# A change to a kernel

A Trainium2 kernel in Tile for eight cores. Each change is traced through the code before it is run; then its result is given, and at the end why.

## The reference

~~~python
import numpy as np
import jax
import jax.numpy as jnp
def _softmax(x, axis=-1):
    return jax.nn.softmax(x, axis=axis)
def _gelu(x):
    return jax.nn.gelu(x, approximate=True)
def _silu(x):
    return jax.nn.silu(x)
def _sigmoid(x):
    return jax.nn.sigmoid(x)
def _layernorm(x, axis=-1, eps=1e-05):
    m = jnp.mean(x, axis=axis, keepdims=True)
    v = jnp.var(x, axis=axis, keepdims=True)
    return (x - m) / jnp.sqrt(v + eps)
def _scatter_add(tgt, idx, src, axis=0):
    return tgt.at[idx].add(src)
def _segment_sum(src, seg, n):
    return jax.ops.segment_sum(src, seg, n)
kernel_name = 'mk_metaformer_d1_conv_nchw512_r4_9f839a'
def setup_float32(seed: int=0):
    np.random.seed(seed)
    _w = jnp.asarray
    def _rec_inputs():
        import jax
        import jax.numpy as jnp
        _gk = jax.random.key(0)
        x = -0.0003957 + 1 * jax.random.normal(jax.random.fold_in(_gk, 1), (8, 128, 56, 56), jnp.float32)
        return x
    x = _rec_inputs()
    def _L0_conv_setup():
        import jax, jax.numpy as jnp
        import numpy as np
        KSZ = 7
        HEADS = 16
        DIM = 128
        key = jax.random.key(0)
        k0, k1, k2, k3 = jax.random.split(key, 4)
        B, C, H, W = (8, DIM, 56, 56)
        x = jax.random.normal(k0, (B, C, H, W), jnp.float32)
        qkv_w = jax.random.normal(k1, (3 * C, C), jnp.float32) * 0.02
        rpb = jax.random.normal(k2, (HEADS, 2 * KSZ - 1, 2 * KSZ - 1), jnp.float32) * 0.02
        proj_w = jax.random.normal(k3, (C, C), jnp.float32) * 0.02
        proj_b = jnp.zeros((C,), jnp.float32)
        return {'x': x, 'qkv_w': qkv_w, 'rpb': rpb, 'proj_w': proj_w, 'proj_b': proj_b}
    _L0_conv_all = _L0_conv_setup()
    _L0_conv_in = {k: v for k, v in _L0_conv_all.items() if k in ('qkv_w', 'rpb', 'proj_w', 'proj_b')}
    del _L0_conv_all
    def _L0_ffn_setup():
        import jax, jax.numpy as jnp
        import numpy as np
        TOP_K = 2
        key = jax.random.key(0)
        ks = jax.random.split(key, 6)
        B, T, C, E, H = (4, 1024, 128, 8, 512)
        x = jax.random.normal(ks[0], (B, T, C), dtype=jnp.float32)
        W_router = jax.random.normal(ks[1], (C, E), dtype=jnp.float32) * 0.02
        W1 = jax.random.normal(ks[2], (E, C, H), dtype=jnp.float32) * 0.02
        b1 = jnp.zeros((E, H), dtype=jnp.float32)
        W2 = jax.random.normal(ks[3], (E, H, C), dtype=jnp.float32) * 0.02
        b2 = jnp.zeros((E, C), dtype=jnp.float32)
        return {'x': x, 'W_router': W_router, 'W1': W1, 'b1': b1, 'W2': W2, 'b2': b2}
    _L0_ffn_all = _L0_ffn_setup()
    _L0_ffn_in = {k: v for k, v in _L0_ffn_all.items() if k in ('W_router', 'W1', 'b1', 'W2', 'b2')}
    del _L0_ffn_all
    return {'x': x, 'L0_conv_qkv_w': _L0_conv_in['qkv_w'], 'L0_conv_rpb': _L0_conv_in['rpb'], 'L0_conv_proj_w': _L0_conv_in['proj_w'], 'L0_conv_proj_b': _L0_conv_in['proj_b'], 'L0_ffn_W_router': _L0_ffn_in['W_router'], 'L0_ffn_W1': _L0_ffn_in['W1'], 'L0_ffn_b1': _L0_ffn_in['b1'], 'L0_ffn_W2': _L0_ffn_in['W2'], 'L0_ffn_b2': _L0_ffn_in['b2']}
def reference_float32(x, L0_conv_qkv_w, L0_conv_rpb, L0_conv_proj_w, L0_conv_proj_b, L0_ffn_W_router, L0_ffn_W1, L0_ffn_b1, L0_ffn_W2, L0_ffn_b2):
    import jax
    import jax.numpy as jnp
    def _L0_conv_ref(x, qkv_w, rpb, proj_w, proj_b):
        import jax, jax.numpy as jnp
        import numpy as np
        KSZ = 7
        HEADS = 16
        DIM = 128
        B, C, H, W = x.shape
        h, d = (HEADS, C // HEADS)
        scale = d ** (-0.5)
        r = KSZ // 2
        xf = x.transpose(0, 2, 3, 1)
        qkv = (xf @ qkv_w.T).reshape(B, H, W, 3, h, d).transpose(3, 0, 4, 1, 2, 5)
        q, k, v = (qkv[0] * scale, qkv[1], qkv[2])
        si = jnp.clip(jnp.arange(H) - r, 0, H - KSZ)
        sj = jnp.clip(jnp.arange(W) - r, 0, W - KSZ)
        ii = jnp.arange(H)
        jj = jnp.arange(W)
        logits = []
        for a in range(KSZ):
            ka = jnp.take(k, si + a, axis=2)
            bias_i = rpb[:, si + a - ii + (KSZ - 1)]
            for c in range(KSZ):
                kac = jnp.take(ka, sj + c, axis=3)
                bj = sj + c - jj + (KSZ - 1)
                l = jnp.einsum('bhijd,bhijd->bhij', q, kac) + bias_i[:, :, bj][None]
                logits.append(l)
        logits = jnp.stack(logits, axis=-1)
        attn = jax.nn.softmax(logits, axis=-1)
        out = jnp.zeros_like(q)
        t = 0
        for a in range(KSZ):
            va = jnp.take(v, si + a, axis=2)
            for c in range(KSZ):
                vac = jnp.take(va, sj + c, axis=3)
                out = out + attn[..., t, None] * vac
                t += 1
        out = out.transpose(0, 2, 3, 1, 4).reshape(B, H, W, C)
        y = out @ proj_w.T + proj_b
        return y.transpose(0, 3, 1, 2)
    def _L0_ffn_ref(x, W_router, W1, b1, W2, b2):
        import jax, jax.numpy as jnp
        import numpy as np
        TOP_K = 2
        B, T, C = x.shape
        E = W_router.shape[1]
        x_flat = x.reshape(B * T, C)
        logits = x_flat @ W_router
        probs = jax.nn.softmax(logits, axis=-1)
        topk_p, topk_i = jax.lax.top_k(probs, TOP_K)
        topk_p = topk_p / topk_p.sum(axis=-1, keepdims=True)
        combine = (jax.nn.one_hot(topk_i, E, dtype=x_flat.dtype) * topk_p[..., None]).sum(axis=1)
        out = jnp.zeros_like(x_flat)
        for e in range(E):
            h = jax.nn.relu(x_flat @ W1[e] + b1[e])
            y = h @ W2[e] + b2[e]
            out = out + combine[:, e:e + 1] * y
        return out.reshape(B, T, C)
    def _gn(v, G=32, eps=1e-05):
        B_, C_, H_, W_ = v.shape
        g = v.reshape(B_, G, C_ // G, H_, W_)
        m = jnp.mean(g, axis=(2, 3, 4), keepdims=True)
        s = jnp.var(g, axis=(2, 3, 4), keepdims=True)
        return ((g - m) / jnp.sqrt(s + eps)).reshape(v.shape)
    def _ln_c(v, eps=1e-06):
        m = jnp.mean(v, axis=1, keepdims=True)
        s = jnp.var(v, axis=1, keepdims=True)
        return (v - m) / jnp.sqrt(s + eps)
    def _ln_t(v, eps=1e-05):
        m = jnp.mean(v, axis=-1, keepdims=True)
        s = jnp.var(v, axis=-1, keepdims=True)
        return (v - m) / jnp.sqrt(s + eps)
    def _to_tokens(v):
        B_, C_, H_, W_ = v.shape
        return v.reshape(B_, C_, H_ * W_).transpose(0, 2, 1)
    def _from_tokens(t, like):
        B_, C_, H_, W_ = like.shape
        return t.transpose(0, 2, 1).reshape(B_, C_, H_, W_)
    x = x + _L0_conv_ref(_ln_c(x), L0_conv_qkv_w, L0_conv_rpb, L0_conv_proj_w, L0_conv_proj_b)
    t = _to_tokens(x)
    t = t + _L0_ffn_ref(_ln_t(t), L0_ffn_W_router, L0_ffn_W1, L0_ffn_b1, L0_ffn_W2, L0_ffn_b2)
    x = _from_tokens(t, x)
    return x
_drawn_inputs = setup_float32
def setup_float32(seed=0):
    import zlib
    import numpy as np
    out = dict(_drawn_inputs(seed))
    spreads = {'L0_conv_proj_b': (0.0, 0.1), 'L0_ffn_b1': (0.0, 0.376), 'L0_ffn_b2': (0.0, 0.1)}
    factors = {'L0_conv_qkv_w': 5.569, 'L0_conv_rpb': 8.0, 'L0_conv_proj_w': 5.564}
    for name, (base, spread) in spreads.items():
        noise = np.random.default_rng([zlib.crc32(name.encode()), seed]).standard_normal(out[name].shape)
        drawn = base * np.exp(spread * noise) if base else spread * noise
        out[name] = jnp.asarray(drawn.astype(out[name].dtype))
    for name, factor in factors.items():
        out[name] = (out[name] * factor).astype(out[name].dtype)
    return out
def setup_inputs():
    return {k: jnp.asarray(v).astype(jnp.bfloat16) for k, v in setup_float32(0).items()}
def reference(**inputs):
    out = reference_float32(**{k: v.astype(jnp.float32) for k, v in inputs.items()})
    return jax.tree.map(lambda v: v.astype(jnp.bfloat16), out)
~~~

## The kernel

This version passes the check below.

~~~python
import contextlib
import numpy as np
import ml_dtypes
from concourse import mybir
import concourse.bass as bass
from collections import deque
BF = mybir.dt.bfloat16
F32 = mybir.dt.float32
AF = mybir.ActivationFunctionType
ALU = mybir.AluOpType
AX = mybir.AxisListType
STARTS = [5 * i for i in range(10)]
QR = [(0, 8)] + [(5 * i + 3, 5 * i + 8) for i in range(1, 9)] + [(48, 56)]
QW = [(0, 8), (3, 8), (3, 11)]
def ctype(i):
    return 0 if i == 0 else (2 if i == 9 else 1)
def input_shard_spec():
    return {"x": (("core_a", "core_b", "hbm"), None, None, None)}
KCOLS = {}
def consts(nc):
    parts = []
    def put(name, m):
        m = m.reshape(128, -1)
        off = sum(p.shape[1] for p in parts)
        KCOLS[name] = (off, m.shape[1])
        parts.append(m.astype(np.float32))
    put("ident", np.eye(128))
    put("cen", np.eye(128) - 1.0 / 128)
    put("ones", np.full((128, 1), 1.0 / 128))
    e4 = np.zeros((128, 4, 32))
    for h in range(4):
        e4[:, h, 8 * h:8 * h + 8] = 1
    put("e4", e4)
    drop = np.eye(128)
    drop[127, :] = -1
    drop[:, 127] = 0
    put("drop", drop)
    mk = np.zeros((11, 11, 11, 11))
    for q in range(11):
        s = min(max(q - 3, 0), 4)
        for r in range(11):
            t = min(max(r - 3, 0), 4)
            mk[s:s + 7, t:t + 7, q, r] = 1
    put("mk", np.concatenate([mk.reshape(121, 121), np.zeros((7, 121))], 0))
    b16 = np.zeros((128, 16))
    b16[np.arange(128), np.arange(128) // 8] = 1
    put("b16", b16)
    put("one1", np.ones((128, 128)))
    big = np.concatenate(parts, 1)
    f = np.zeros((128, 20), np.float32)
    for p in range(128):
        f[p, (p % 32) // 8] = 8 ** -0.5
    f[:, 8] = 1e-6
    f[:, 9] = 1e-5
    f[:127, 10] = 1
    f[127, 11] = 1
    f[:, 12:20] = 8 - np.arange(8)
    return nc.inline_tensor(big.astype(ml_dtypes.bfloat16), "k_big"), nc.inline_tensor(f, "k_f")
SEC_MID = [[0, 1, 2], [3, 4, 5, 6], [7, 8, 9]]
NRM_MID = [2, 1]
SEC_EDGE = [[0, 1], [2, 3, 4], [5, 6, 7], [8, 9]]
NRM_EDGE = [2, 2]
GUARD = 32.0
def runs(sec):
    out = []
    for b in sec:
        if out and ctype(out[-1][0]) == ctype(b):
            out[-1].append(b)
        else:
            out.append([b])
    return out
def width(b):
    return QR[b][1] - QR[b][0]
def kernel(tc, ins, outs):
    nc = tc.nc
    x_d, wqkv_d, rpb_d = ins["x"], ins["L0_conv_qkv_w"], ins["L0_conv_rpb"]
    wp_d, pb_d = ins["L0_conv_proj_w"], ins["L0_conv_proj_b"]
    wr_d, w1_d, b1_d = ins["L0_ffn_W_router"], ins["L0_ffn_W1"], ins["L0_ffn_b1"]
    w2_d, b2_d = ins["L0_ffn_W2"], ins["L0_ffn_b2"]
    out_d = outs[0]
    kbig, kf_d = consts(nc)
    NCH, CH = 7, 448
    stk = contextlib.ExitStack()
    with stk:
        per = stk.enter_context(tc.sbuf_pool(name="per", bufs=1))
        wk = stk.enter_context(tc.sbuf_pool(name="wk", bufs=2))
        evp = stk.enter_context(tc.sbuf_pool(name="ev", bufs=3))
        wk1 = stk.enter_context(tc.sbuf_pool(name="wk1", bufs=1))
        ptp = stk.enter_context(tc.sbuf_pool(name="pt", bufs=4))
        bigp = stk.enter_context(tc.psum_pool(name="big", bufs=2))
        odp = stk.enter_context(tc.psum_pool(name="od", bufs=1))
        pyp = stk.enter_context(tc.psum_pool(name="py", bufs=1))
        msp = stk.enter_context(tc.psum_pool(name="ms", bufs=2))
        nc.scalar.preload_act_table_set("natural_log_exp_and_others")
        xb = per.tile([128, 3136], BF, name="xb")
        xv = x_d[0].rearrange("c h w -> c (h w)")
        kb = per.tile([128, kbig.shape[1]], BF, name="kb")
        kf = per.tile([128, 20], F32, name="kf")
        wraw = per.tile([128, 4, 128], BF, name="wraw")
        PADF, PADB, RW = 128, 192, 2776
        rscr = nc.dram_tensor("rpb_scr", [1, PADF + 2704 + PADB], BF)
        nc.sync.dma_start(out=rscr[:, PADF:PADF + 2704], in_=rpb_d[:, :, :].rearrange("(o h) a b -> o (h a b)", o=1))
        zpad = per.tile([1, PADB], BF, name="zpad")
        nc.vector.memset(zpad[:], 0.0)
        nc.scalar.dma_start(out=rscr[:, 0:PADF], in_=zpad[:, 0:PADF])
        nc.scalar.dma_start(out=rscr[:, PADF + 2704:], in_=zpad[:])
        nc.sync.dma_start(out=xb[:, 0:896], in_=xv[:, 0:896])
        nc.scalar.dma_start(out=kb[:], in_=kbig[:, :])
        nc.sync.dma_start(out=wraw[:, 0:3, :], in_=wqkv_d[:, :].rearrange("(t o) i -> o t i", t=3))
        nc.scalar.dma_start(out=wraw[:, 3, :], in_=wp_d[:, :])
        rpt = per.tile([16, 169], BF, name="rpt")
        nc.sync.dma_start(out=rpt[:], in_=rpb_d[:, :, :].rearrange("h a b -> h (a b)"))
        nc.scalar.dma_start(out=kf[:], in_=kf_d[:, :])
        pb = per.tile([128, 1], BF, name="pb")
        with nc.allow_non_contiguous_dma("small"):
            nc.sync.dma_start(out=pb[:], in_=pb_d[:].rearrange("(p o) -> p o", o=1))
        pbf = per.tile([128, 1], F32, name="pbf")
        nc.gpsimd.tensor_copy(pbf[:], pb[:])
        rsh = per.tile([128, RW], BF, name="rsh")
        for ky in range(11):
            src = rscr[:, PADF - 72 + 13 * ky:PADF - 72 + 13 * ky + RW]
            src = bass.AP(tensor=src.tensor, offset=src.offset, ap=[[1, 11], [1, RW]])
            (nc.sync, nc.scalar)[ky % 2].dma_start(out=rsh[11 * ky:11 * ky + 11, :], in_=src)
        nc.sync.dma_start(out=xb[:, 896:1792], in_=xv[:, 896:1792])
        nc.sync.dma_start(out=xb[:, 1792:3136], in_=xv[:, 1792:3136])
        def K(name):
            o, n = KCOLS[name]
            return kb[:, o:o + n]
        ident, cen, ones, drop, b16, one1 = K("ident"), K("cen"), K("ones"), K("drop"), K("b16"), K("one1")
        e4 = K("e4").rearrange("p (h c) -> p h c", h=4)
        mk = K("mk")
        w1 = per.tile([128, 8, 512], BF, name="w1")
        w127 = [evp.tile([128, 8, CH], BF, name="ev")[:].rearrange("p a b -> p (a b)")[:, 0:2048].rearrange("p (e h) -> p e h", e=4) for _ in range(2)]
        w2 = per.tile([128, 8, 4, 128], BF, name="w2")
        nc.sync.dma_start(out=w1[:], in_=w1_d[:, :, :].rearrange("e c h -> c e h"))
        s = w1_d[0, 127:128, :]
        for k in range(2):
            nc.sync.dma_start(out=w127[k], in_=bass.AP(tensor=s.tensor, offset=s.offset + k * 4 * 128 * 512, ap=[[0, 128], [128 * 512, 4], [1, 512]]))
        for e in range(8):
            nc.sync.dma_start(out=w2[:, e], in_=w2_d[e].rearrange("(t p) c -> p t c", p=128))
        b2 = per.tile([8, 128], BF, name="b2")
        nc.sync.dma_start(out=b2[:], in_=b2_d[:, :])
        wrr = per.tile([128, 8], BF, name="wrr")
        nc.sync.dma_start(out=wrr[:], in_=wr_d[:, :])
        vps = [per.tile([128, 10, 4, 128], BF, name=f"vp{i}") for i in range(2)]
        for v in vps:
            nc.gpsimd.memset(v[:], 0.0)
        wT = per.tile([128, 4, 128], BF, name="wT")
        wm = wk.tile([128, 3, 1], F32, name="wm")
        wc = wk.tile([128, 4, 128], BF, name="wc")
        nc.vector.tensor_reduce(wm[:], wraw[:, 0:3, :], axis=AX.X, op=ALU.add)
        nc.vector.tensor_scalar(wm[:], wm[:], -1.0 / 128, None, op0=ALU.mult)
        nc.vector.tensor_tensor(wc[:, 0:3], wraw[:, 0:3, :], wm[:].to_broadcast([128, 3, 128]), op=ALU.add)
        nc.vector.tensor_copy(wc[:, 3, :].rearrange("p (j h d) -> p h j d", h=4, j=4), wraw[:, 3, :].rearrange("p (h j d) -> p h j d", h=4, j=4))
        tp = msp.tile([128, 4, 128], BF, name="ms")
        for t in range(4):
            nc.tensor.transpose(tp[:, t], wc[:, t, :], ident)
        nc.scalar.copy(wT[:], tp[:])
        def rstd_a(src, c0, n):
            T = 4 * n
            s = slice(c0 * CH, (c0 + n) * CH)
            sq = wk1.tile([128, 2 * CH], BF, name="sq")
            nc.vector.tensor_mul(sq[:, 0:n * CH], src[:, s], src[:, s])
            st = msp.tile([128, T, 2], F32, name="ms")
            for t in range(T):
                u = c0 * CH + 112 * t
                nc.tensor.matmul(st[0:112, t, 0:1], src[:, u:u + 112], ones, start=True, stop=True)
                nc.tensor.matmul(st[0:112, t, 1:2], sq[:, 112 * t:112 * t + 112], ones, start=True, stop=True)
            return st
        def rstd_b(st, n, ei):
            T = 4 * n
            P = slice(0, 112)
            sv = wk.tile([128, 12, 2], F32, name="sv")
            v = wk.tile([128, 12], F32, name="var")
            rs = wk.tile([128, 12], F32, name="rs")
            hi = wk.tile([128, 2, 12], BF, name="hi")
            nc.vector.tensor_copy(sv[P, 0:T], st[P])
            nc.vector.tensor_mul(v[P, 0:T], sv[P, 0:T, 0], sv[P, 0:T, 0])
            nc.vector.tensor_sub(v[P, 0:T], sv[P, 0:T, 1], v[P, 0:T])
            nc.vector.tensor_scalar(v[P, 0:T], v[P, 0:T], 0.0, None, op0=ALU.max)
            nc.scalar.activation(v[P, 0:T], v[P, 0:T], AF.Ln, bias=kf[P, 8 + ei:9 + ei])
            nc.scalar.activation(rs[P, 0:T], v[P, 0:T], AF.Exp, scale=-0.5)
            nc.vector.tensor_copy(hi[P, 0, 0:T], rs[P, 0:T])
            nc.vector.tensor_sub(hi[P, 1, 0:T], rs[P, 0:T], hi[P, 0, 0:T])
            return hi
        def rstd_c(hi, src, dst, c, cl):
            rb = msp.tile([128, CH], F32, name="ms")
            for t in range(4):
                for k in range(2):
                    nc.tensor.matmul(rb[:, 112 * t:112 * t + 112], hi[0:112, k, 4 * cl + t:4 * cl + t + 1].to_broadcast([112, 128]),
                                     ident[0:112, 0:112], start=k == 0, stop=k == 1)
            nc.vector.tensor_mul(dst, src[:, c * CH:c * CH + CH], rb[:])
        x1 = per.tile([128, 3136], BF, name="x1")
        kts = per.tile([128, 10, 616], BF, name="kts")
        xns = per.tile([128, 10, 616], BF, name="xns")
        qbd = per.tile([128, 4, 3136], BF, name="qbd")
        rmx = [per.tile([128, 2], F32, name=f"rmx{i}") for i in range(4)]
        safe = [per.tile([128, 1], F32, name=f"safe{i}") for i in range(4)]
        fl = [per.tile([1, 1], F32, name=f"fl{i}") for i in range(4)]
        rok = per.tile([1, 1], F32, name="rok")
        GR = [(0, 2), (2, 2), (4, 2), (6, 1)]
        def pre_qk(c, sqs, cl, xn):
            s = slice(c * CH, c * CH + CH)
            xs = slice(cl * CH, cl * CH + CH)
            ps = bigp.tile([128, 2, 512], F32, name="big")
            for t in range(2):
                nc.tensor.matmul(ps[:, t, 0:CH], wT[:, t, :], xn[:, xs], start=True, stop=True)
            qt = wk.tile([128, CH], BF, name="qt")
            nc.scalar.copy(qt[:], ps[:, 0, 0:CH])
            a = xn[:, cl * CH:cl * CH + 1]
            src = bass.AP(tensor=a.tensor, offset=a.offset, ap=[list(a.ap[0]), [5, 10], [56, 8], [1, 11]])
            nc.vector.tensor_copy(xns[:, :, 88 * c:88 * c + 88].rearrange("p b (r x) -> p b r x", r=8), src)
            a = ps[:, 1, 0:1]
            src = bass.AP(tensor=a.tensor, offset=a.offset, ap=[list(a.ap[0]), [5, 10], [56, 8], [1, 11]])
            nc.scalar.copy(kts[:, :, 88 * c:88 * c + 88].rearrange("p b (r x) -> p b r x", r=8), src)
            for h in range(4):
                nc.vector.tensor_scalar(qbd[:, h, s], qt[:], kf[:, h:h + 1], None, op0=ALU.mult)
            nc.scalar.activation(sqs[:, 1, cl * CH:cl * CH + CH], ps[:, 1, 0:CH], AF.Square)
            nc.gpsimd.tensor_mul(sqs[:, 0, cl * CH:cl * CH + CH], qt[:], qt[:])
        def guard(g, sqs):
            n = GR[g][1]
            P = slice(0, 112)
            nm = msp.tile([128, 2, 8, 16], F32, name="ms")
            for t in range(4 * n):
                for k in range(2):
                    nc.tensor.matmul(nm[P, k, t, :], sqs[:, k, 112 * t:112 * t + 112], b16, start=True, stop=True)
            nc.vector.tensor_reduce(rmx[g][P], nm[P, :, 0:4 * n, :].rearrange("p k t h -> p k (t h)"), axis=AX.X, op=ALU.max)
            if g:
                nc.vector.tensor_max(rmx[g][P], rmx[g][P], rmx[g - 1][P])
            rb = wk.tile([128, 2], BF, name="rmb")
            nc.vector.tensor_copy(rb[P], rmx[g][P])
            tr = msp.tile([1, 2, 112], F32, name="ms")
            for k in range(2):
                nc.tensor.matmul(tr[:, k, :], rb[P, k:k + 1], ident[P, 0:112], start=True, stop=True)
            m2 = wk.tile([1, 2], F32, name="gm2")
            nc.vector.tensor_reduce(m2[:], tr[:], axis=AX.X, op=ALU.max)
            pr = wk.tile([1, 1], F32, name="gpr")
            nc.vector.tensor_mul(pr[:], m2[:, 0:1], m2[:, 1:2])
            nc.vector.tensor_scalar(fl[g][:], pr[:], 8.0 * GUARD * GUARD, rok[:, 0:1], op0=ALU.is_le, op1=ALU.mult)
            fb = wk.tile([1, 1], BF, name="gfb")
            nc.vector.tensor_copy(fb[:], fl[g][:])
            bc = msp.tile([128, 1], F32, name="ms")
            nc.tensor.matmul(bc[:], one1[0:1, :], fb[:], start=True, stop=True)
            nc.vector.tensor_copy(safe[g][:], bc[:])
        def bias_guard():
            rm = wk.tile([16, 1], F32, name="rm")
            nc.vector.tensor_reduce(rm[:], rpt[:], axis=AX.X, op=ALU.max, apply_absolute_value=True)
            rb = wk.tile([16, 1], BF, name="rmb2")
            nc.vector.tensor_copy(rb[:], rm[:])
            tr = msp.tile([1, 16], F32, name="ms")
            nc.tensor.matmul(tr[:], rb[:], ident[0:16, 0:16], start=True, stop=True)
            nc.vector.tensor_reduce(rok[:], tr[:], axis=AX.X, op=ALU.max)
            nc.vector.tensor_scalar(rok[:], rok[:], 8.0, None, op0=ALU.is_le)
        tabs = {}
        for a in range(3):
            for b in range(3):
                tabs[a, b] = per.tile([128, 16, (QW[a][1] - QW[a][0]) * (QW[b][1] - QW[b][0])], BF, name=f"tab{a}{b}")
        def table(a, b, eng):
            (y0, y1), (x0, x1_) = QW[a], QW[b]
            ny, nx = y1 - y0, x1_ - x0
            base = 72 + (6 - y0) * 13 + (6 - x0)
            s = rsh[0:121, base:base + 1]
            src = bass.AP(tensor=s.tensor, offset=s.offset, ap=[list(s.ap[0]), [169, 16], [-13, ny], [-1, nx]])
            m = mk[0:121, 11 * y0 + x0:11 * y0 + x0 + 1]
            m = bass.AP(tensor=m.tensor, offset=m.offset, ap=[list(m.ap[0]), [0, 16], [11, ny], [1, nx]])
            eng.tensor_mul(tabs[a, b][0:121].rearrange("p h (y x) -> p h y x", y=ny), src, m)
        aux, faux = deque(), deque()
        done = set()
        def add(fn, tag=None, q=aux):
            q.append((fn, tag))
        def pump(q=aux, n=1):
            for _ in range(n):
                if q:
                    fn, tag = q.popleft()
                    fn()
                    done.add(tag)
        def require(tag):
            while tag not in done:
                pump()
        def add_pre(g):
            c0, n = GR[g]
            S = {}
            def a():
                S["st"] = rstd_a(xb, c0, n)
            def b():
                S["hi"] = rstd_b(S["st"], n, 0)
                S["xn"] = wk.tile([128, 2 * CH], BF, name="xn")
                S["sqs"] = wk.tile([128, 2, 2 * CH], BF, name="sqs")
            add(a)
            add(b)
            for c in range(c0, c0 + n):
                add(lambda c=c: rstd_c(S["hi"], xb, S["xn"][:, (c - c0) * CH:(c - c0) * CH + CH], c, c - c0))
            for c in range(c0, c0 + n):
                add(lambda c=c: pre_qk(c, S["sqs"], c - c0, S["xn"]))
            add(lambda: guard(g, S["sqs"]), ("pre", g))
        qb4 = qbd[:].rearrange("p h (r c) -> p h r c", r=56)
        cur = {}
        def vproj(br, i0, n):
            r0 = STARTS[br]
            vp = vps[br % 2]
            ps = msp.tile([128, 4, 128], F32, name="ms")
            for i in range(n):
                nc.tensor.matmul(ps[0:121, i, :], xns[:, i0 + i, 11 * r0:11 * r0 + 121], wT[:, 2, :], start=True, stop=True)
            o = vp[0:121, i0, 0, 0:8]
            o = bass.AP(tensor=o.tensor, offset=o.offset, ap=[list(o.ap[0]), [512, n], [136, 4], [32, 4], [1, 8]])
            (nc.scalar.copy if i0 == 4 else nc.vector.tensor_copy)(o, ps[0:121, 0:n, :].rearrange("p i (h j d) -> p i h j d", h=4, j=4))
        def add_v(br):
            for i0, n in ((0, 4), (4, 4), (8, 2)):
                add(lambda i0=i0, n=n: vproj(br, i0, n), ("v", br) if i0 == 8 else None)
        def qk(br, sec, pr):
            r0, (qa, qb_) = STARTS[br], QR[br]
            nr = qb_ - qa
            lg = bigp.tile([128, 2, 512], F32, name="big")
            o = 0
            for b in sec:
                n, ca = 4 * nr * width(b), QR[b][0]
                for ti in range(2):
                    t = 32 * (2 * pr + ti)
                    nc.tensor.matmul(lg[0:121, ti, o:o + n], kts[t:t + 32, b, 11 * r0:11 * r0 + 121],
                                     qb4[t:t + 32, :, qa:qb_, ca:ca + width(b)], start=True, stop=True, tile_position=(t, 0))
                o += n
            P = ptp.tile([128, 2, 512], BF, name="P")
            g = (r0 + 10) // 16
            nc.scalar.activation(P[0:121, :, 0:o], lg[0:121, :, 0:o], AF.Exp, scale=safe[g][0:121, 0:1])
            o = 0
            for rn in runs(sec):
                nb, n = len(rn), 4 * nr * width(rn[0])
                pv = P[0:121, :, o:o + nb * n].rearrange("p t (i c) -> p t i c", i=nb)
                tb = tabs[ctype(br), ctype(rn[0])][0:121, 8 * pr:8 * pr + 8, :]
                nc.vector.tensor_mul(pv, pv, tb.rearrange("p (t o h) q -> p t o (h q)", t=2, o=1).to_broadcast([121, 2, nb, n]))
                o += nb * n
            return P
        def av(br, sec, pr, P, OD, off, last):
            nr = QR[br][1] - QR[br][0]
            vp = vps[br % 2]
            o, oo = 0, off
            for b in sec:
                nq = nr * width(b)
                for ti in range(2):
                    hl = 2 * pr + ti
                    for j in range(4):
                        nc.tensor.matmul(OD[32 * j:32 * j + 32, 0, oo:oo + nq], vp[0:121, b, hl, 32 * j:32 * j + 32],
                                         P[0:121, ti, o + j * nq:o + j * nq + nq], start=oo == 0 and hl == 0, stop=False, tile_position=(0, 32 * j))
                o += 4 * nq
                oo += nq
            o, oo = 0, off
            rs = runs(sec)
            for rn in rs:
                nb, nq = len(rn), nr * width(rn[0])
                for ti in range(2):
                    hl = 2 * pr + ti
                    pv = P[0:121, ti, o:o + nb * 4 * nq].rearrange("p (b j q) -> p b j q", b=nb, j=4)
                    for j in range(4):
                        nc.tensor.matmul(OD[32 * j:32 * j + 32, 1, oo:oo + nb * nq].rearrange("p (b q) -> p b q", b=nb), e4[0:121, hl, :],
                                         pv[:, :, j, :], start=False, stop=last and rn is rs[-1] and ti == 1, tile_position=(0, 32 * j))
                o += nb * 4 * nq
                oo += nb * nq
            return oo
        def norm(br, blks, OD, N):
            qa, qb_ = QR[br]
            nr = qb_ - qa
            rd = wk.tile([128, 224], F32, name="rd")
            nc.scalar.activation(rd[:, 0:N], OD[:, 1, 0:N], AF.Ln)
            nc.scalar.activation(rd[:, 0:N], rd[:, 0:N], AF.Exp, scale=-1.0)
            at = wk.tile([128, 224], BF, name="at")
            off, u0 = 0, 0
            for rn in runs(blks):
                k, w = len(rn), width(rn[0])
                ov = at[:, 0:N].rearrange("p (y x) -> p y x", y=nr)[:, :, u0:u0 + k * w].rearrange("p y (k x) -> p k y x", k=k)
                sl = slice(off, off + nr * k * w)
                nc.vector.tensor_mul(ov, OD[:, 0, sl].rearrange("p (k y x) -> p k y x", k=k, y=nr),
                                     rd[:, sl].rearrange("p (k y x) -> p k y x", k=k, y=nr))
                off, u0 = sl.stop, u0 + k * w
            x0 = QR[blks[0]][0]
            def fin():
                pr = msp.tile([128, 224], F32, name="ms")
                nc.tensor.matmul(pr[:, 0:N], wT[:, 3, :], at[:, 0:N], start=True, stop=True)
                def img(t):
                    return t[:].rearrange("p (r c) -> p r c", r=56)[:, qa:qb_, x0:x0 + u0]
                nc.vector.scalar_tensor_tensor(img(x1), pr[:, 0:N].rearrange("p (y x) -> p y x", y=nr), pbf[:, 0:1],
                                               img(xb), op0=ALU.add, op1=ALU.add)
            return fin
        units = []
        for br in range(10):
            edge = br in (0, 9)
            secs, nrm = (SEC_EDGE, NRM_EDGE) if edge else (SEC_MID, NRM_MID)
            i = 0
            for k in nrm:
                blks = sum(secs[i:i + k], [])
                for m in range(k):
                    for pr in range(2):
                        units.append((br, secs[i + m], pr, m == 0 and pr == 0, m == k - 1 and pr == 1, blks))
                i += k
        wr = per.tile([128, 8], BF, name="wr")
        cscr = nc.dram_tensor("c_scr", [NCH, 8, CH], BF)
        ffnq = deque()
        def wprep():
            ps = msp.tile([128, 8], F32, name="ms")
            nc.tensor.matmul(ps[:], drop, wrr[:], start=True, stop=True)
            nc.vector.tensor_copy(wr[:], ps[:])
        def top2(rl, cb):
            P = slice(0, 112)
            B = [112, 4, 8]
            l, k1, k2, l2 = [wk.tile([128, 4, 8], F32, name=n) for n in ("l", "k1", "k2", "l2")]
            m1, m2, mm, d, c1 = [wk.tile([128, 4, 1], F32, name=n) for n in ("m1", "m2", "mm", "d", "c1")]
            pri = kf[P, 12:20].rearrange("p (o e) -> p o e", o=1).to_broadcast(B)
            def first(k, v, m):
                nc.vector.tensor_reduce(m[P], v[P], axis=AX.X, op=ALU.max)
                nc.vector.tensor_tensor(k[P], v[P], m[P].to_broadcast(B), op=ALU.is_equal)
                nc.vector.tensor_mul(k[P], k[P], pri)
                nc.vector.tensor_reduce(mm[P], k[P], axis=AX.X, op=ALU.max)
                nc.vector.tensor_tensor(k[P], k[P], mm[P].to_broadcast(B), op=ALU.is_equal)
            nc.vector.tensor_copy(l[P], rl[P])
            first(k1, l, m1)
            nc.vector.scalar_tensor_tensor(l2[P], k1[P], -1e30, l[P], op0=ALU.mult, op1=ALU.add)
            first(k2, l2, m2)
            nc.vector.tensor_sub(d[P], m2[P], m1[P])
            nc.scalar.activation(d[P], d[P], AF.Exp)
            nc.vector.tensor_scalar(c1[P], d[P], 1.0, None, op0=ALU.add)
            nc.vector.reciprocal(c1[P], c1[P])
            nc.vector.tensor_mul(d[P], d[P], c1[P])
            nc.vector.tensor_mul(k1[P], k1[P], c1[P].to_broadcast(B))
            nc.vector.tensor_mul(k2[P], k2[P], d[P].to_broadcast(B))
            nc.vector.tensor_add(cb[P], k1[P], k2[P])
        def add_ffn(c):
            S = {}
            s = slice(c * CH, c * CH + CH)
            def p1():
                S["st"] = rstd_a(x1, c, 1)
            def p2():
                S["hi"] = rstd_b(S["st"], 1, 1)
            def p3():
                S["xr"] = wk.tile([128, CH], BF, name="xr")
                rstd_c(S["hi"], x1, S["xr"][:], c, 0)
            def p4():
                ps = msp.tile([128, CH], F32, name="ms")
                nc.tensor.matmul(ps[:], cen, S["xr"][:], start=True, stop=True)
                S["xl"] = wk.tile([128, CH], BF, name="xl")
                nc.scalar.activation(S["xl"][:], ps[:], AF.Identity, scale=kf[:, 10:11], bias=kf[:, 11:12])
            def p5():
                rl = msp.tile([128, 4, 8], F32, name="ms")
                for t in range(4):
                    nc.tensor.matmul(rl[0:112, t, :], S["xl"][:, 112 * t:112 * t + 112], wr[:], start=True, stop=True)
                S["cb"] = wk.tile([128, 4, 8], BF, name="cb")
                top2(rl, S["cb"])
            def p6():
                tp = msp.tile([8, CH], BF, name="ms")
                for t in range(4):
                    nc.tensor.transpose(tp[:, 112 * t:112 * t + 112], S["cb"][0:112, t, :], ident[0:112, 0:112])
                S["cT"] = wk.tile([8, CH], BF, name="cT")
                nc.vector.tensor_copy(S["cT"][:], tp[:])
                nc.sync.dma_start(out=cscr[c], in_=S["cT"][:])
                S["ce"] = wk1.tile([128, 8, CH], BF, name="ce")
                S["xe"] = wk.tile([128, 8, CH], BF, name="xe")
                a = cscr[c, 0:1, :]
                for h in range(2):
                    nc.sync.dma_start(out=S["ce"][:, 4 * h:4 * h + 4], in_=bass.AP(tensor=a.tensor, offset=a.offset + 4 * h * CH, ap=[[0, 128], [CH, 4], [1, CH]]))
            for p in (p1, p2, p3, p4, p5, p6):
                add(p, None, faux)
            def mkxe(e):
                nc.gpsimd.tensor_mul(S["xe"][:, e:e + 2], S["xl"][:].rearrange("p (o n) -> p o n", o=1).to_broadcast([128, 2, CH]), S["ce"][:, e:e + 2])
            def ready():
                for e in range(0, 8, 2):
                    mkxe(e)
            add(ready, None, faux)
            for _ in range(3):
                add(lambda: None, None, faux)
            add(lambda: None, ("ffn", c), faux)
            class Step:
                def __init__(self, e):
                    self.e = e
                def f1a(self):
                    e = self.e
                    ph = bigp.tile([128, 2, 512], F32, name="big")
                    for t in range(2):
                        nc.tensor.matmul(ph[:, t, 0:CH], w1[:, e, 128 * t:128 * t + 128], S["xe"][:, e], start=True, stop=True)
                    self.h0 = wk.tile([128, 2, CH], BF, name="h0")
                    nc.scalar.activation(self.h0[:], ph[:, :, 0:CH], AF.Relu)
                def f1b(self):
                    e = self.e
                    self.h1 = wk.tile([128, 2, CH], BF, name="h1")
                    for t in range(2):
                        ph = msp.tile([128, CH], F32, name="ms")
                        nc.tensor.matmul(ph[:], w1[:, e, 256 + 128 * t:384 + 128 * t], S["xe"][:, e], start=True, stop=True)
                        nc.vector.tensor_scalar(self.h1[:, t], ph[:], 0.0, None, op0=ALU.max)
                def f2a(self):
                    e = self.e
                    if e == 0:
                        S["py"] = pyp.tile([128, CH], F32, name="py")
                        nc.tensor.matmul(S["py"][:], b2[:], S["cT"][:], start=True, stop=False)
                    for t in range(2):
                        nc.tensor.matmul(S["py"][:], w2[:, e, t, :], self.h0[:, t], start=False, stop=False)
                def f2b(self):
                    e = self.e
                    for t in range(2):
                        nc.tensor.matmul(S["py"][:], w2[:, e, 2 + t, :], self.h1[:, t], start=False, stop=e == 7 and t == 1)
                    if e == 7:
                        mine = wk.tile([128, CH], BF, name="mine")
                        nc.vector.tensor_add(mine[:], S["py"][:], x1[:, s])
                        send(c, mine)
            for e in range(8):
                ffnq.append((("ffn", c), Step(e)))
        def send(c, mine):
            s = slice(c * CH, c * CH + CH)
            ev = evp.tile([128, 8, CH], BF, name="ev")
            e_ = ev[:]
            with tc.collective(replica_groups=[list(range(8))], shared_outs=[e_], sems=1) as cc:
                (recv,) = cc.sems
                cc.remote_dma_broadcast_einops(e_, mine[:], remote_sem=recv, repeat="R p f -> S p R f")
                cc.wait_inc(recv, 16, acquire=[e_])
            nc.sync.dma_start(out=out_d.rearrange("r c h w -> c r (h w)")[:, :, s], in_=e_)
        add_pre(0)
        pump(n=2)
        bias_guard()
        pump(n=len(aux))
        nc.vector.tensor_scalar(rsh[0:121], rsh[0:121], 8.0, -8.0, op0=ALU.min, op1=ALU.max)
        nc.scalar.activation(rsh[0:121], rsh[0:121], AF.Exp)
        for b in range(3):
            table(0, b, nc.vector)
        for b in (0, 1, 2):
            table(1, b, nc.gpsimd)
        for e in range(8):
            nc.gpsimd.tensor_sub(w1[:, e], w1[:, e], w127[e // 4][:, e % 4])
        nc.sync.dma_start(out=w1[127:128, :, :].rearrange("p e h -> p (e h)"), in_=b1_d[:, :].rearrange("(o e) h -> o (e h)", o=1))
        for b in range(3):
            table(2, b, nc.gpsimd)
        add_v(0)
        add_pre(1)
        add_v(1)
        add(wprep, "wprep")
        add_pre(2)
        add_pre(3)
        OD = {"t": None, "off": 0}
        pend_a = deque()
        pend_f = None
        fins = deque()
        ui, nch = 0, 0
        def av_unit(u, P):
            nonlocal nch
            br, sec, pr, first, last, blks = u
            require(("v", br))
            if first:
                OD["t"], OD["off"] = odp.tile([128, 2, 256], F32, name="OD"), 0
            end = av(br, sec, pr, P, OD["t"], OD["off"], last)
            if pr == 1:
                OD["off"] = end
            return last
        while ui < len(units) or pend_a or ffnq or pend_f or faux:
            if ui < len(units):
                u = units[ui]
                ui += 1
                br = u[0]
                require(("pre", (STARTS[br] + 10) // 16))
                if u[3] and u[1][0] == 0 and 1 <= br < 9:
                    add_v(br + 1)
                pend_a.append((u, qk(u[0], u[1], u[2])))
                ready_a = len(pend_a) > 2
            else:
                ready_a = bool(pend_a)
            nxt_f = None
            if ffnq and ffnq[0][0] in done:
                nxt_f = ffnq.popleft()[1]
                nxt_f.f1a()
            fins_now, fins = fins, deque()
            if ready_a:
                u, P = pend_a.popleft()
                if av_unit(u, P):
                    br = u[0]
                    f = norm(br, u[5], OD["t"], OD["off"])
                    fins.append((f, br, u[5][-1] == 9))
            if pend_f:
                pend_f.f2a()
            if nxt_f:
                nxt_f.f1b()
            if pend_f:
                pend_f.f2b()
            for f, br, endrow in fins_now:
                f()
                if endrow:
                    if br == 0:
                        require("wprep")
                    while nch < NCH and (nch + 1) * 8 <= QR[br][1]:
                        add_ffn(nch)
                        nch += 1
            pend_f = nxt_f
            pump()
            pump(faux)
~~~

## The check

Each version is built for the chip and then run in the instruction-level simulator with its race detector on. The run must end, and the outputs must be finite and agree with the reference within bounds. A version can fail by a data race, a semaphore race, a deadlock, NaN or inf, wrong values, a read of memory that it has not written, or a refusal by the build. The simulator fills memory that was never written with NaN and refuses most reads of bytes that still belong to an earlier tile. Tile gives a tile its slot at its first write; tiles of one tag take their slots in the order in which the code first writes them, while other ready work may be reordered; a deadlock over slots is found when the kernel is built.

## Change 1, to the kernel above

~~~diff
--- before.py
+++ after.py
@@ -544,6 +544,8 @@
             end = av(br, sec, pr, P, OD["t"], OD["off"], last)
             if pr == 1:
                 OD["off"] = end
+            if last and blks[-1] == 9 and br < 8:
+                add_v(br + 2)
             return last
         while ui < len(units) or pend_a or ffnq or pend_f or faux:
             if ui < len(units):
@@ -551,8 +553,6 @@
                 ui += 1
                 br = u[0]
                 require(("pre", (STARTS[br] + 10) // 16))
-                if u[3] and u[1][0] == 0 and 1 <= br < 9:
-                    add_v(br + 1)
                 pend_a.append((u, qk(u[0], u[1], u[2])))
                 ready_a = len(pend_a) > 2
             else:
@@ -583,5 +583,5 @@
                         add_ffn(nch)
                         nch += 1
             pend_f = nxt_f
-            pump()
+            pump(n=2)
             pump(faux)
~~~

### Trace

1. Hunks in order.
 - `av_unit` gains `if last and blks[-1] == 9 and br < 8: add_v(br + 2)`. It queues three `vproj` items, which allocate tag "ms" (2 PSUM slots), read `xns`, and write `vps[br % 2]`.
 - The main loop loses `add_v(br + 1)`, formerly queued at a band's first unit for 1 <= br < 9.
 - `pump()` becomes `pump(n=2)`: two `aux` items per trip, so "ms", "big" and wk tiles are first written in another interleaving.

2. Is every band's V still queued exactly once? Before the loop, `add_v(0)` and `add_v(1)` run. A band's final unit has `blks[-1] == 9` with `last` true. Edge bands have groups [0..4] and [5..9]; middle bands have [0..6] and [7..9]. Only the second group ends in 9, and `last` is true only at m = k-1, pr = 1. The line therefore fires once per band, and br 0..7 queues bands 2..9. No band is missed or doubled.

3. Can `require(("v", br))` spin on an empty queue? `while tag not in done: pump()` never ends if the tag was never queued. Band br is required at its first AV unit. Units leave `pend_a` in order, so the last AV of br-2 has already passed and queued it. For br = 9 the queueing point is the end of band 7. The tag ("v", br) belongs to i0 = 8, the third item, so all three writes precede it. Closed.

4. Does `vproj(br+2)` overwrite a `vps` buffer still needed by band br? `end = av(...)` is emitted before the new `add_v`, so all readers of `vps[br % 2]` are already in the code. Tile then orders the writes after those readers. Formerly the blocks 0-3 write could be emitted while one old AV unit on blocks 7-9 remained; the new place removes that overlap. Between the two, band br+1 uses the other buffer. Stale off-diagonal bytes are no issue either: the strided output touches the same diagonal 8-column places each time, and the rest stay zero from the initial memset.

5. Is `xns` written before V reads it? V of band 2 reads rows 10..20, which need group 1 (rows 16..31). Queue positions: v0 1-3, pre1 4-10, v1 11-13, wprep 14, pre2 15-21, pre3 22-26, v2 27-29. v1 reads rows 5..15, covered by group 0, which was drained before the loop. v9 reads rows 45..55, and pre3 precedes it in the FIFO. Closed by the queue order.

6. First trips by hand. Trip 0 runs items 1,2; trip 1 runs 3,4; trip 2 needs v0, which is done. Band 0 has 8 units, so its last AV is on trip 9, after 18 items; v2 joins at 27. Trip 9 runs 19,20. By trip 13, items 27 and 28 run, and 29 on trip 14. Band 2 starts at unit 14, with its AV on trip 16. `require(("pre", 1))` at trip 14 is already met. In the last bands, v9 is queued at the end of band 7 and has band 8's six units to drain.

7. Can the two "ms" slots deadlock? `st` from `rstd_a` lives until `rstd_b`. Item 22 (pre3 `a`) falls on trip 10, where band 0's `fin` has just queued chunk 0, so `pump(faux)` runs p1: both slots are held. On trip 11 there is no `f1b` and no `fin`; item 23's `nc.vector.tensor_copy(sv[P, 0:T], st[P])` comes next in code and frees one before item 24's `rstd_c` asks. p2 then frees the other. Even elsewhere, the copy needs only `st` and an "sv" slot, not a later "ms" tile. Closed.

8. Other tags: "sq" has one slot, but its readers are matmuls emitted in the same function. "hi", "xn" and "sqs" have two, with consecutive pre groups sequential in the FIFO. "big" tiles are consumed within their function or unit, and `P` has 4 slots with at most 3 pending.

9. Termination and syntax: `add_v` is defined before `av_unit` is called, and `pump(q=aux, n=1)` accepts n=2. `wprep` is item 14, done by trip 6, ahead of band 0's `fin`. The output chunk path is unchanged. No operand or shape is new.

10. Forecast: the riskiest access is the early rewrite of `vps[br % 2]`, closed by the preceding `end = av(...)`. The next, two live `st` tiles, is closed by the `sv` copy. No fault stands, so a pass is expected.

Verdict before the run: it passes the check (chance of passing: 91 in 100).

### Result

The version passed the check.

## Why change 1 passed

A near version gave wrong values:

~~~text
AssertionError: relative error 1.073677e-01 > 2e-2
assert 0.10736771898880236 < 0.02
~~~

From that version to this one:

~~~diff
--- before.py
+++ after.py
@@ -459,10 +459,11 @@
                 add(p, None, faux)
             def mkxe(e):
-                (nc.gpsimd if e else nc.vector).tensor_mul(S["xe"][:, e:e + 2], S["xl"][:].rearrange("p (o n) -> p o n", o=1).to_broadcast([128, 2, CH]), S["ce"][:, e:e + 2])
+                nc.gpsimd.tensor_mul(S["xe"][:, e:e + 2], S["xl"][:].rearrange("p (o n) -> p o n", o=1).to_broadcast([128, 2, CH]), S["ce"][:, e:e + 2])
             def ready():
                 for e in range(0, 8, 2):
                     mkxe(e)
             add(ready, None, faux)
-            add(lambda: None, None, faux)
+            for _ in range(3):
+                add(lambda: None, None, faux)
             add(lambda: None, ("ffn", c), faux)
             class Step:
@@ -544,4 +545,6 @@
             if pr == 1:
                 OD["off"] = end
+            if last and blks[-1] == 9 and br < 8:
+                add_v(br + 2)
             return last
         while ui < len(units) or pend_a or ffnq or pend_f or faux:
@@ -551,6 +554,4 @@
                 br = u[0]
                 require(("pre", (STARTS[br] + 10) // 16))
-                if u[3] and u[1][0] == 0 and 1 <= br < 9:
-                    add_v(br + 1)
                 pend_a.append((u, qk(u[0], u[1], u[2])))
                 ready_a = len(pend_a) > 2
~~~

The riskiest place is the reuse of `vps[br % 2]`: band br+2's V overwrites band br's. The last unit of a middle band reads blocks 7, 8 and 9, and AV runs two trips behind `qk`. The added `add_v(br + 2)` stands after `end = av(...)` of the band's last unit, so every read of the old V precedes the overwrite in code, and Tile orders the later write after those reads.

The near version already had `pump(n=2)`, since that line is not among its differences, but kept `add_v(br + 1)` at a band's first unit. At band 3's first unit, trip 20, the queue holds only v4. The trip's two pumps write blocks 0-3 and 4-7 of `vps[0]`; on trip 21 band 2's last unit reads block 7 with band 4's V in it. Bands 2 to 7 each lose block 7 for `pr == 1`. This order is written in the code, so Tile keeps it and no race is reported: only `relative error 1.073677e-01 > 2e-2`. The message names no buffer, but the other differing lines change engine and delay, not values.

In the original kernel the same `add_v(br + 1)` was protected by `pump()`: one item, blocks 0-3, before that last unit. The deciding rule comes from the code: emission order fixes which V is read.

The trace in hindsight. The forecast was right. Step 4 decided it: all reads of band br's V precede the new `add_v`, and the earlier margin was a write of blocks 0-3 against a remaining read of blocks 7-9. It stopped short of saying that two pumps at the old place would reach block 7. The recounts hold: item 22 on trip 10, items 27 and 28 on trip 13, and band 2's first AV on trip 16. The pass settles for the build and simulator the step 7 doubt over two live `st` tiles; a chip was not run.

To carry over. When a work queue is drained faster, recount which parts of a double-buffered tile each trip rewrites against consumers still pending behind a software pipeline; queue the refill after the last consumer is emitted, since Tile preserves a wrong program order without complaint.
